# A change to a kernel

A Trainium2 kernel in raw Bass. Each change is traced through the code before it is run; then its result is given, and at the end why.

## The inputs

From the reference program:

~~~python
kernel_name = 'mk_early_fusion_d1_tok_img1024_r4_9833e4'
~~~

The reference program's inputs, by name, type and shape:

~~~text
x: float32 [32, 3, 96, 96]
txt: float32 [32, 32, 256]
L0_tok_W: float32 [768, 256]
L0_tok_b: float32 [256]
L0_tok_cls_token: float32 [1, 1, 256]
L0_tok_pos_embedding: float32 [1, 37, 256]
L0_tok_gamma: float32 [256]
L0_tok_beta: float32 [256]
L0_attn_Wq: float32 [256, 1024]
L0_attn_Wk: float32 [256, 1024]
L0_attn_Wv: float32 [256, 1024]
L0_attn_Wo: float32 [1024, 256]
L0_attn_rel_bias_table: float32 [32, 16]
L0_ffn_gate_w: float32 [256, 8]
L0_ffn_Wu: float32 [8, 256, 64]
L0_ffn_Wv: float32 [8, 256, 64]
L0_ffn_Wo: float32 [8, 64, 256]
~~~

## The kernel

This version passes the check below. Parts that the changes do not touch are left out, as marked.

~~~python
from contextlib import ExitStack
import numpy as np
import concourse.bass as bass
from concourse import mybir
F32 = mybir.dt.float32
F32R = mybir.dt.float32r
ALU = mybir.AluOpType
ACT = mybir.ActivationFunctionType
AX = mybir.AxisListType
P = 128
BATCH, CHAN, IMG, PATCH = 32, 3, 96, 16
SIDE = IMG // PATCH
NPATCH = SIDE * SIDE
NTOK = NPATCH + 1
NTXT = 32
S = NTOK + NTXT
SP = S + 1
D = 256
KD = D // P
PDIM = CHAN * PATCH * PATCH
KT = PDIM // P
HEADS, DH = 16, 64
PAIRS = HEADS // 2
HALF = PAIRS // 2
GB = 4
GROUPS = BATCH // GB
COLS = GB * SP
PCOLS = GB * NPATCH
E, R = 8, 64
FT = E * R // P
SLOTS = 2 * PAIRS
NREL = 2 * S - 1
BUCKETS = 32
EPS = 1e-5
SCALE = DH ** -0.5
PIECE = 768
TOP2_STEPS = 11
def fillers(n):
    return {
        0: [("B", "woa", 1)],
        1: [("B", "wob", 0)],
        2: [("B", "wob", 1)],
        3: [("F", "tok", 0), ("B", "aback", 0)],
        4: [("F", "tok", 1), ("B", "aback", 1)],
        5: [("F", "tback", 0), ("F", "tback", 1)],
        7: [("B", "xb", 0), ("B", "xb", 1)],
        8: [("B", "logit", 0), ("B", "u", 0), ("B", "v", 0)],
        9: [("B", "u", 1), ("B", "v", 1)],
        10: [("B", "u", 2), ("B", "v", 2)],
        11: [("B", "u", 3), ("B", "v", 3), ("B", "wT", 0), ("F", "xf", 0), ("F", "xf", 1)],
        12: [("A", "woa", 0), ("B", "mix", 0), ("B", "mix", 1), ("B", "mix", 2), ("B", "mix", 3)],
        13: [("B", "down", 0)],
        14: [("B", "down", 1)],
        15: [("B", "yback", 0), ("B", "yback", 1)],
    }.get(n, [])
def projections(n):
    if n % 2 == 1:
        return [("q", (n + 5) // 2), ("k", (n + 5) // 2)]
    return [("vback", (n + 2) // 2), ("vT", (n + 4) // 2)]
def exists(g, off):
    return not isinstance(g, int) or 0 <= g + off < GROUPS
def slot_jobs(g, n):
    off = {"F": 1, "A": 0, "B": -1}
    fill = [(k, i) for side, k, i in fillers(n) if exists(g, off[side])]
    proj = [(k, p) for k, p in projections(n) if exists(g, p // PAIRS)]
    return fill, proj
def body_jobs(g):
    return [j for n in range(SLOTS) for part in slot_jobs(g, n) for j in part]
SIDED = ("tok", "xf", "xb", "q", "k", "vback", "logit", "wT")
LOOP_FROM, LOOP_TO = 1, GROUPS - 1
BODY_LIST = {g: body_jobs(g) for g in range(-1, GROUPS + 1)}
BODY_BASE = {g: sum(len(BODY_LIST[b]) for b in range(-1, g)) for g in range(-1, GROUPS + 1)}
PER_BODY = len(BODY_LIST[LOOP_FROM])
SIDED_BASE = {g: sum(k in SIDED for b in range(-1, g) for k, _ in BODY_LIST[b]) for g in range(-1, GROUPS + 1)}
SIDED_PER_BODY = sum(k in SIDED for k, _ in BODY_LIST[LOOP_FROM])
assert PER_BODY % 2 == 0
class Job:
    def __init__(self, g, kind, i, off=0):
        if isinstance(g, int):
            body, g = g + off, 0
            at = BODY_LIST[body].index((kind, i))
            number, sided = BODY_BASE[body] + at, SIDED_BASE[body]
        else:
            body, back = LOOP_FROM, LOOP_FROM - off
            at = BODY_LIST[body].index((kind, i))
            number, sided = BODY_BASE[body] + at - PER_BODY * back, SIDED_BASE[body] - SIDED_PER_BODY * back
        sided += sum(k in SIDED for k, _ in BODY_LIST[body][:at + 1])
        self.bank = number % 2
        self.number = g * PER_BODY + number
        self.before = g * (PER_BODY // 2) + number // 2
        self.sided = g * SIDED_PER_BODY + sided
def projected(g, kind, p):
    early = p < {"q": 3, "k": 3, "vT": 2, "vback": 1}[kind]
    return Job(g, kind, p + PAIRS, -1) if early else Job(g, kind, p)
def alive(g, m):
    return not isinstance(g, int) or 0 <= SLOTS * g + m < SLOTS * GROUPS
def at_least(eng, semaphore, value):
    if not isinstance(value, int) or value > 0:
        eng.wait_ge(semaphore, value)
def build(nc, xp, txt, wtok, btok, cls, pos, gamma, beta, wqkv, wo, table, gatew, wup, wdown, onehot, out):
    with ExitStack() as ctx:
        def sb(name, shape, dt=F32):
            return ctx.enter_context(nc.sbuf_tensor(name, shape, dt))
        def pb(name):
            return ctx.enter_context(nc.psum_tensor(name, [P, 2, 512], F32))
        def sem(name):
            return ctx.enter_context(nc.semaphore(name))
        def pair_of(name, shape):
            return [sb(f"{name}_hi", shape, F32R), sb(f"{name}_lo", shape, F32R)]
        Wtok = pair_of("Wtok", [P, KT, D])
# ... lines 111 to 116 left out
        ident = sb("ident", [P, P])
        select = sb("select", [E, FT, P], F32R)
        earlier = sb("earlier", [P, E, E])
# ... lines 120 to 124 left out
        bias = sb("bias", [S, HEADS, S])
# ... lines 126 to 133 left out
        XT = pair_of("XT", [P, KD, GB, SP])
        XB = pair_of("XB", [P, KD, GB, SP])
        ln = {k: dict(st=sb(f"st_{k}", [S, GB, 6]), mv=sb(f"mv_{k}", [S, GB, 2]), ve=sb(f"ve_{k}", [S, GB]),
                      rs=sb(f"rs_{k}", [S, GB]), nm=sb(f"nm_{k}", [S, GB])) for k in ("tok", "front", "back")}
        Q = [pair_of(f"Q{i}", [P, GB, SP]) for i in range(2)]
        K = [sb(f"K{i}", [P, GB, 2, SP], F32R) for i in range(2)]
        vT = sb("vT", [P, GB, SP])
        V = [pair_of(f"V{i}", [S, GB, P]) for i in range(2)]
        prob = sb("prob", [S, 4, 4, S])
# ... lines 143 to 145 left out
        PT = [sb(f"PT{i}", [S, 2, 2, 2, SP], F32R) for i in range(2)]
# ... lines 147 to 151 left out
        logit = sb("logit", [S, GB, E])
        above = sb("above", [S, GB, E, E])
        same = sb("same", [S, GB, E, E])
# ... lines 155 to 160 left out
        wT = pair_of("wT", [E, GB, SP])
# ... lines 162 to 167 left out
        clsb = h_res[0:NTOK, 0, :]
        onehot_sb = h_mid[0:BUCKETS, 0, 0:NREL]
        table_sb = h_mid[0:BUCKETS, 1, 0:HEADS]
        psS, psT, psC, psD = pb("psS"), pb("psT"), pb("psC"), pb("psD")
        consts_loaded = sem("consts_loaded")
        masks_ready = sem("masks_ready")
        masks_made = sem("masks_made")
# ... lines 175 to 182 left out
        bias_done = sem("bias_done")
        bias_ready = sem("bias_ready")
        dense_done = sem("dense_done")
        taken = [sem("even_bank_taken"), sem("odd_bank_taken")]
        side_a = sem("side_a")
        scores_done, scores_a, bias_added, scores_summed = map(sem, ("scores_done", "scores_a", "bias_added", "scores_summed"))
        max_ready, shifted, exp_done, sum_ready, recip_ready, probs_ready = map(
            sem, ("max_ready", "shifted", "exp_done", "sum_ready", "recip_ready", "probs_ready"))
        probsT_done, probsT_hi, probsT_lo = map(sem, ("probsT_done", "probsT_hi", "probsT_lo"))
# ... lines 192 to 198 left out
        tanh_ready, s_hi, s_lo = map(sem, ("tanh_ready", "s_hi", "s_lo"))
        def part(w, *index):
            return [t[(slice(None), *index)] for t in w]
        tok_pieces = [(wtok[:, 3 * i:3 * i + 3, :], *part(Wtok, slice(3 * i, 3 * i + 3))) for i in range(2)]
# ... lines 203 to 212 left out
        FIRST = 3
        split_slot = {(-1, 2): 3, (-1, 6): 4, (-1, 9): 5, (-1, 11): 6}
        split_slot.update({(0, n): 7 + n for n in range(len(pieces) - 7)})
        def staged(i):
            shape = pieces[i][1].shape
            v = stage[:, i % 2, 0:int(np.prod(shape[1:]))]
            if len(shape) == 3:
                return v.rearrange("p (a b) -> p a b", a=shape[1])
            return v.rearrange("p (a b c) -> p a b c", a=shape[1], b=shape[2])
        def images(ap):
            return ap.rearrange("p (b s) -> p b s", b=GB)
        def rows(ap):
            return ap.rearrange("p (b e) -> p b e", b=2)
# ... lines 226 to 228 left out
            def load_piece(i):
                if i >= 2:
                    sp.wait_ge(piece_split, i - 1)
                sp.dma_start(staged(i), pieces[i][0]).then_inc(piece_loaded[i % 2], 16)
            def group_of(t, first, count):
                return t[first:first + count] if isinstance(first, int) else t[bass.ds(first, count)]
# ... lines 235 to 284 left out
        def _(pe):
            def three(out_ap, w, x, first, last):
                pe.matmul(out_ap, w[0], x[0], start=first, stop=False)
                pe.matmul(out_ap, w[0], x[1], start=False, stop=False)
                return pe.matmul(out_ap, w[1], x[0], start=False, stop=last)
            def wait_taken(*jobs, before=None):
                for job in {job.bank: job for job in jobs if not before or job.bank != before.bank}.values():
                    pe.wait_ge(taken[job.bank], job.before + 1)
            def dense(g, kind, i):
# ... lines 294 to 355 left out
                elif kind == "mix":
                    wait_taken(Job(g, "wT", 0), before=job)
                    pe.matmul(ps[:, 0:COLS], select[:, i, :], wT[0][:, :, :], start=True, stop=False)
                    mm = pe.matmul(ps[:, 0:COLS], select[:, i, :], wT[1][:, :, :], start=False, stop=True)
                elif kind == "down":
                    pe.wait_ge(s_lo, g * FT)
                    for t in range(FT):
                        mm = three(ps[:, 0:COLS], [w[:, t, P * i:P * i + P] for w in Wdown],
                                   [x[:, t, :] for x in sT], t == 0, t == FT - 1)
                mm.then_inc(dense_done, 1)
            def scores(g, m):
                p = m // 2
                if m % 2 == 0:
                    wait_taken(projected(g, "q", p), projected(g, "k", p))
                at_least(pe, scores_summed, g * SLOTS + m)
                for b in range(2):
                    img, at = 2 * (m % 2) + b, 256 * b
                    for h in range(2):
                        r = slice(DH * h, DH * h + DH)
                        pe.matmul(psS[0:S, h, at:at + 2 * SP], Q[p % 2][0][r, img, 0:S], K[p % 2][r, img, :, :],
                                  start=True, stop=False)
                        mm = pe.matmul(psS[0:S, h, at + SP:at + 2 * SP], Q[p % 2][1][r, img, 0:S],
                                       K[p % 2][r, img, 0, :], start=False, stop=True)
                mm.then_inc(scores_done, 1)
            def probs_transposed(g, m):
                pe.wait_ge(probs_ready, g * SLOTS + (m + 1))
                at_least(pe, probsT_lo, g * SLOTS + (m - 1))
                for b in range(2):
                    for h in range(2):
                        at = SP * (2 * b + h)
                        mm = pe.transpose(psT[0:S, m % 2, at:at + S], prob[:, m % 4, 2 * h + b, :], ident[0:S, 0:S])
                mm.then_inc(probsT_done, 1)
            def context(g, m):
                p = m // 2
                if m % 2 == 0:
                    wait_taken(projected(g, "vback", p))
                pe.wait_ge(probsT_lo, g * SLOTS + (m + 1))
                at_least(pe, ctx_summed, g * SLOTS + m)
                for b in range(2):
                    img = 2 * (m % 2) + b
                    pe.matmul(psC[:, b, 0:4 * SP], V[p % 2][0][:, img, :], PT[m % 2][:, b, :, :, :],
                              start=True, stop=False)
                    mm = pe.matmul(psC[:, b, 2 * SP:4 * SP], V[p % 2][1][:, img, :], PT[m % 2][:, b, 0, :, :],
                                   start=False, stop=True)
                mm.then_inc(ctx_done, 1)
# ... lines 401 to 440 left out
        def _(act):
            def piece(i):
                act.wait_ge(piece_loaded[i % 2], 16 * (i // 2 + 1))
                act.copy(pieces[i][1], staged(i)).then_inc(piece_hi, 1)
            def dense(g, kind, i):
                if kind in ("tback", "wob", "aback", "yback", "v", "mix"):
                    return
                job = Job(g, kind, i)
                ps = psD[:, job.bank, :]
                act.wait_ge(dense_done, job.number + 1)
                if kind == "tok":
                    if i == 1:
                        last = Job(g, "tok", 0)
                        act.wait_ge(taken[last.bank], last.before + 1)
                    act.copy(tok_a[:], ps[:, 0:PCOLS]).then_inc(side_a, 1)
                elif kind in ("xf", "xb"):
                    act.copy((XT if kind == "xf" else XB)[0][:, i, :, 0:S],
                             images(ps[:, 0:COLS])[:, :, 0:S]).then_inc(side_a, 1)
                elif kind == "q":
                    at_least(act, scores_done, g * SLOTS + (2 * i - 2))
                    act.copy(Q[i % 2][0][:, :, :], images(ps[:, 0:COLS])).then_inc(side_a, 1)
                elif kind == "k":
                    act.copy(K[i % 2][:, :, 0, :], images(ps[:, 0:COLS])).then_inc(side_a, 1)
                elif kind == "vT":
                    act.copy(vT[:, :, :], images(ps[:, 0:COLS])).then_inc(taken[job.bank], 1)
                elif kind == "vback":
                    at_least(act, ctx_done, g * SLOTS + (2 * i - 2))
                    act.copy(V[i % 2][0][:, :, :], images(ps[0:S, :])).then_inc(side_a, 1)
                elif kind == "woa":
                    if isinstance(g, int) and g == 0 and i == 0:
                        act.wait_ge(piece_split, len(pieces))
                    act.copy(wo_part[:, i, :], ps[:, 0:COLS]).then_inc(taken[job.bank], 1)
                elif kind == "down":
                    act.copy(aT[:, i, :, :], images(ps[:, 0:COLS])).then_inc(taken[job.bank], 1)
                elif kind == "logit":
                    act.copy(logit_a[:], images(ps[0:S, 0:2 * E * GB])[:, :, 0:E]).then_inc(side_a, 1)
                elif kind == "u":
                    if i > 0:
                        last = Job(g, "u", i - 1)
                        act.wait_ge(taken[last.bank], last.before + 1)
                    act.activation(th[:], ps[:, 0:COLS], ACT.Tanh, scale=0.5).then_inc(tanh_ready, 1)
                elif kind == "wT":
                    act.copy(wT[0][:, :, 0:S], images(ps[0:E, 0:COLS])[:, :, 0:S]).then_inc(side_a, 1)
            def normalise(g, kind, off, src):
                act.wait_ge(ln_shift[kind], g + (off + 1))
                for b in range(GB):
                    last = act.activation(xn[:, b, :], src[:, b, :], ACT.Identity,
                                          bias=ln[kind]["nm"][:, b:b + 1], scale=ln[kind]["rs"][:, b:b + 1])
                last.then_inc(ln_out[kind], 1)
            def body(g):
                static = isinstance(g, int)
                for n in range(SLOTS):
                    fill, proj = slot_jobs(g, n)
                    if alive(g, n + 3):
                        m = n + 3
                        act.wait_ge(scores_done, g * SLOTS + (m + 1))
                        act.activation(prob[:, m % 4, :, :],
                                       psS[0:S, :, :].rearrange("p h (b c) -> p (h b) c", b=2)[:, :, 0:S],
                                       ACT.Copy, scale=SCALE).then_inc(scores_a, 1)
                    if alive(g, n + 2):
                        m = n + 2
                        act.wait_ge(shifted, g * SLOTS + (m + 1))
                        act.activation(prob[:, m % 4, :, :], prob[:, m % 4, :, :], ACT.Exp).then_inc(exp_done, 1)
                    for kind, i in fill[:1]:
                        dense(g, kind, i)
                    if alive(g, n):
                        m = n
                        act.wait_ge(probsT_done, g * SLOTS + (m + 1))
                        at_least(act, ctx_done, g * SLOTS + (m - 1))
                        act.copy(PT[m % 2][:, :, 0, :, 0:S],
                                 psT[0:S, m % 2, 0:4 * SP].rearrange("p (b h c) -> p b h c", b=2, h=2)[:, :, :, 0:S])\
                           .then_inc(probsT_hi, 1)
                    for kind, i in fill[1:]:
                        dense(g, kind, i)
                    if n == 10 and exists(g, -1):
                        act.wait_ge(top2_step, g * TOP2_STEPS + (5 - TOP2_STEPS))
                        act.activation(gate[:], gate[:], ACT.Exp).then_inc(logit_exp, 1)
                    if alive(g, n - 1):
                        m = n - 1
                        act.wait_ge(ctx_done, g * SLOTS + (m + 1))
                        at_least(act, ctx_summed, g * SLOTS + m)
                        act.copy(ctx_a[:, :, :], psC[:, :, 0:2 * SP]).then_inc(ctx_a_ready, 1)
                    for kind, i in proj:
                        dense(g, kind, i)
                    if n == 0 and exists(g, 1):
                        act.wait_ge(x_loaded, g * 16 + 32)
                        act.copy(x_pix[:, :, 0, :], x_raw[:, :, :]).then_inc(x_hi, 1)
                    if n == 6 and exists(g, -1):
                        normalise(g, "back", -1, h_res)
                    if n == 10 and exists(g, 1):
                        normalise(g, "front", 1, h_new)
                    if n == 12 and exists(g, -1):
                        for t in range(FT):
                            job = Job(g, "mix", t)
                            act.wait_ge(taken[job.bank], job.before + 1)
                            act.copy(sT[0][:, t, :], act_f[:, t, :]).then_inc(s_hi, 1)
                    if n % 2 == 0 and alive(g, n - 1):
                        m = n - 1
                        p = (m // 2) % PAIRS
                        act.wait_ge(ctx_summed, g * SLOTS + (m + 1))
                        act.copy(ctxT[0][:, p, :], ctx_f[:, p % 2, :, :].rearrange("p b s -> p (b s)")).then_inc(ctx_hi, 1)
                    if static and (g, n) in split_slot:
                        piece(split_slot[g, n])
# ... lines 544 to 558 left out
        def _(dve):
            def lo_part(lo, full, hi):
                return dve.tensor_tensor(lo, full, hi.bitcast(F32), ALU.subtract)
            def piece(i):
                dve.wait_ge(piece_hi, i + 1)
                lo_part(pieces[i][2], staged(i), pieces[i][1]).then_inc(piece_split, 1)
            def dense(g, kind, i):
                if kind in ("vT", "woa", "down"):
                    return
                job = Job(g, kind, i)
                ps = psD[:, job.bank, :]
                free = taken[job.bank]
                if kind in SIDED:
                    dve.wait_ge(side_a, job.sided)
                else:
                    dve.wait_ge(dense_done, job.number + 1)
                if kind == "tok":
                    dve.tensor_tensor(images(tokT[:, i, 0:GB * NTOK])[:, :, 1:NTOK], images(ps[:, PCOLS:2 * PCOLS]), images(tok_a[:]),
                                      ALU.add).then_inc(free, 1)
                elif kind == "tback":
                    at_least(dve, mid_loaded, g * 16 + 16)
                    dve.tensor_tensor(h_new[0:NTOK, 2 * i:2 * i + 2, :], rows(ps[0:NTOK, :]),
                                      posb[:].unsqueeze(1).to_broadcast((NTOK, 2, D)), ALU.add).then_inc(free, 1)
                elif kind in ("xf", "xb"):
                    X = XT if kind == "xf" else XB
                    lo_part(X[1][:, i, :, 0:S], images(ps[:, 0:COLS])[:, :, 0:S], X[0][:, i, :, 0:S]).then_inc(free, 1)
                elif kind == "q":
                    lo_part(Q[i % 2][1][:, :, :], images(ps[:, 0:COLS]), Q[i % 2][0][:, :, :]).then_inc(free, 1)
                elif kind == "k":
                    lo_part(K[i % 2][:, :, 1, :], images(ps[:, 0:COLS]), K[i % 2][:, :, 0, :]).then_inc(free, 1)
                elif kind == "vback":
                    lo_part(V[i % 2][1][:, :, :], images(ps[0:S, :]), V[i % 2][0][:, :, :]).then_inc(free, 1)
                elif kind == "wob":
                    first = Job(g, "woa", 0, -1) if i == 0 else Job(g, "woa", 1)
                    dve.wait_ge(taken[first.bank], first.before + 1)
                    dve.tensor_tensor(aT[:, i, :, :], images(ps[:, 0:COLS]), images(wo_part[:, i, :]),
                                      ALU.add).then_inc(free, 1)
                elif kind == "aback":
                    dve.wait_ge(res_loaded, g * 16)
                    res = h_res[:, 2 * i:2 * i + 2, :]
                    dve.tensor_tensor(res, rows(ps[0:S, :]), res, ALU.add).then_inc(free, 1)
                elif kind == "yback":
                    dve.tensor_tensor(y[:, 2 * i:2 * i + 2, :], rows(ps[0:S, :]), h_res[:, 2 * i:2 * i + 2, :],
                                      ALU.add).then_inc(free, 1)
                elif kind == "logit":
                    dve.tensor_tensor(logit[:], images(ps[0:S, 0:2 * E * GB])[:, :, E:2 * E], logit_a[:],
                                      ALU.add).then_inc(free, 1)
                elif kind == "u":
                    dve.wait_ge(tanh_ready, g * FT + (i + 1 - FT))
                    dve.scalar_tensor_tensor(act_f[:, i, :], th[:], 1.0, ps[:, 0:COLS], ALU.add, ALU.mult).then_inc(free, 1)
                elif kind == "v":
                    before = Job(g, "u", i)
                    dve.wait_ge(taken[before.bank], before.before + 1)
                    dve.tensor_tensor(act_f[:, i, :], ps[:, 0:COLS], act_f[:, i, :], ALU.mult).then_inc(free, 1)
                elif kind == "wT":
                    lo_part(wT[1][:, :, 0:S], images(ps[0:E, 0:COLS])[:, :, 0:S], wT[0][:, :, 0:S]).then_inc(free, 1)
                elif kind == "mix":
                    dve.tensor_tensor(act_f[:, i, :], ps[:, 0:COLS], act_f[:, i, :], ALU.mult).then_inc(free, 1)
            def statistics(g, kind, off, src, n_rows):
                t = ln[kind]
                for b in range(GB):
                    dve.bn_stats(t["st"][0:n_rows, b, :], src[0:n_rows, b, :])
                dve.drain()
                for b in range(GB):
                    last = dve.bn_aggr(t["mv"][0:n_rows, b, :], t["st"][0:n_rows, b, :])
                last.then_inc(ln_aggr[kind], 1)
                dve.wait_ge(ln_aggr[kind], g + (off + 1))
                dve.tensor_scalar(t["ve"][0:n_rows, :], t["mv"][0:n_rows, :, 1], EPS, None, ALU.add).then_inc(ln_var[kind], 1)
            def shift_of(g, kind, off):
                t = ln[kind]
                dve.wait_ge(ln_rstd[kind], g + (off + 1))
                dve.scalar_tensor_tensor(t["nm"][:, :], t["mv"][:, :, 0], -1.0, t["rs"][:, :],
                                         ALU.mult, ALU.mult).then_inc(ln_shift[kind], 1)
            def top2(g, part_no):
                def step(k):
                    dve.wait_ge(top2_step, g * TOP2_STEPS + (k - TOP2_STEPS))
                four = (S, GB, E, E)
                if part_no == 0:
                    job = Job(g, "logit", 0)
                    dve.wait_ge(taken[job.bank], job.before + 1)
                    of_e = logit[:].unsqueeze(3).to_broadcast(four)
                    of_other = logit[:].unsqueeze(2).to_broadcast(four)
                    dve.tensor_tensor(above[:], of_other, of_e, ALU.is_gt).then_inc(top2_step, 1)
                    dve.tensor_tensor(same[:], of_other, of_e, ALU.is_equal).then_inc(top2_step, 1)
                    dve.tensor_reduce(top[:], logit[:], AX.X, ALU.max).then_inc(top2_step, 1)
                    step(2)
                    dve.tensor_tensor(same[:].rearrange("p b e f -> p b (e f)"), same[:].rearrange("p b e f -> p b (e f)"),
                                      earlier[0:S].rearrange("p e f -> p (e f)").unsqueeze(1).to_broadcast((S, GB, E * E)),
                                      ALU.mult).then_inc(top2_step, 1)
                    step(3)
                    dve.tensor_tensor(gate[:], logit[:], top[:].unsqueeze(2).to_broadcast((S, GB, E)),
                                      ALU.subtract).then_inc(top2_step, 1)
                    step(4)
                    dve.tensor_tensor(above[:], above[:], same[:], ALU.add).then_inc(top2_step, 1)
                    step(6)
                    dve.tensor_reduce(rank[:], above[:], AX.X, ALU.add).then_inc(top2_step, 1)
                    step(7)
                    dve.tensor_scalar(keep[:], rank[:], 1.5, None, ALU.is_lt).then_inc(top2_step, 1)
                else:
                    step(8)
                    dve.wait_ge(logit_exp, g + 0)
                    dve.tensor_tensor(gate[:], gate[:], keep[:], ALU.mult).then_inc(top2_step, 1)
                    step(9)
                    dve.tensor_reduce(wsum[:], gate[:], AX.X, ALU.add).then_inc(top2_step, 1)
                    step(10)
                    dve.reciprocal(wrec[:], wsum[:]).then_inc(top2_step, 1)
                    step(11)
                    dve.scalar_tensor_tensor(gate[:], gate[:], 0.5, wrec[:].unsqueeze(2).to_broadcast((S, GB, E)),
                                             ALU.mult, ALU.mult).then_inc(gate_ready, 1)
            def body(g):
                static = isinstance(g, int)
                for n in range(SLOTS):
                    fill, proj = slot_jobs(g, n)
                    if n == 6 and exists(g, -1):
                        shift_of(g, "back", -1)
                    if n == 10 and exists(g, 1):
                        shift_of(g, "front", 1)
                    if alive(g, n + 2):
                        m = n + 2
                        dve.wait_ge(exp_done, g * SLOTS + (m + 1))
                        dve.tensor_reduce(sm[:, m % 4, :], prob[:, m % 4, :, :], AX.X, ALU.add).then_inc(sum_ready, 1)
                    for kind, i in fill[:1]:
                        dense(g, kind, i)
                    if alive(g, n + 2):
                        m = n + 2
                        dve.wait_ge(sum_ready, g * SLOTS + (m + 1))
                        dve.reciprocal(rc[:, m % 4, :], sm[:, m % 4, :]).then_inc(recip_ready, 1)
                    if alive(g, n + 3):
                        m = n + 3
                        dve.wait_ge(bias_added, g * SLOTS + (m + 1))
                        dve.scalar_tensor_tensor(
                            prob[:, m % 4, :, :],
                            psS[0:S, :, :].rearrange("p h (b c) -> p (h b) c", b=2)[:, :, SP:SP + S],
                            SCALE, prob[:, m % 4, :, :], ALU.mult, ALU.add).then_inc(scores_summed, 1)
                    if alive(g, n):
                        m = n
                        dve.wait_ge(probsT_hi, g * SLOTS + (m + 1))
                        lo_part(PT[m % 2][:, :, 1, :, 0:S],
                                psT[0:S, m % 2, 0:4 * SP].rearrange("p (b h c) -> p b h c", b=2, h=2)[:, :, :, 0:S],
                                PT[m % 2][:, :, 0, :, 0:S]).then_inc(probsT_lo, 1)
                    if alive(g, n + 3):
                        m = n + 3
                        dve.wait_ge(scores_summed, g * SLOTS + (m + 1))
                        dve.tensor_reduce(mx[:, m % 4, :], prob[:, m % 4, :, :], AX.X, ALU.max).then_inc(max_ready, 1)
                    for kind, i in fill[1:]:
                        dense(g, kind, i)
                    if alive(g, n - 1):
                        m = n - 1
                        p, img = (m // 2) % PAIRS, 2 * (m % 2)
                        dve.wait_ge(ctx_a_ready, g * SLOTS + (m + 1))
                        at_least(dve, ctx_lo, g * PAIRS + (m // 2 - 1))
                        for h in range(2):
                            r = slice(DH * h, DH * h + DH)
                            last = dve.tensor_tensor(ctx_f[r, p % 2, img:img + 2, :],
                                                     psC[r, :, SP * (2 + h):SP * (3 + h)],
                                                     ctx_a[r, :, SP * h:SP * h + SP], ALU.add)
                        last.then_inc(ctx_summed, 1)
                    for kind, i in proj:
                        dense(g, kind, i)
                    if exists(g, -1):
                        if n == 4:
                            last = Job(g, "aback", 1)
                            dve.wait_ge(taken[last.bank], last.before + 1)
                            statistics(g, "back", -1, h_res, S)
                        if n == 9:
                            top2(g, 0)
                        if n == 10:
                            top2(g, 1)
                    if exists(g, 1):
                        if n == 5:
                            last = Job(g, "tback", 1)
                            dve.wait_ge(taken[last.bank], last.before + 1)
                            statistics(g, "tok", 1, h_new, NTOK)
                        if n == 6:
                            t = ln["tok"]
                            for b in range(GB):
                                last = dve.scalar_tensor_tensor(h_new[0:NTOK, b, :], h_new[0:NTOK, b, :],
                                                                t["mv"][0:NTOK, b, 0:1], gammab[:], ALU.subtract, ALU.mult)
                            last.then_inc(tok_gamma, 1)
                        if n == 7:
                            t = ln["tok"]
# ... lines 740 to 753 left out
            dve.wait_ge(consts_loaded, 16 * 8)
            dve.tensor_tensor(posb[:], posb[:], clsb, ALU.add).then_inc(posb_ready, 1)
            dve.wait_ge(gate_hi, 1)
            lo_part(Wgate[:, :, 1, :], gate_f[:, :, :], Wgate[:, :, 0, :]).then_inc(gate_split, 1)
            dve.wait_ge(bias_done, 1)
            for c in range(3):
                lo, hi = 32 * c, min(32 * c + 32, S)
                last = dve.tensor_copy(bias[:, :, lo:hi], (psS, psT, psC)[c][0:S, 0, 0:HEADS * (hi - lo)]
                                       .rearrange("p (k h) -> p h k", h=HEADS))
            last.then_inc(bias_ready, 1)
            dve.wait_ge(posb_ready, 1)
            dve.wait_ge(pads_zero, 1)
# ... lines 766 to 774 left out
        def _(pool):
            def power(g, kind, off, n_rows):
                t = ln[kind]
                pool.wait_ge(ln_var[kind], g + (off + 1))
                pool.tensor_tensor(t["rs"][0:n_rows, :], t["ve"][0:n_rows, :], minus_half[0:n_rows, :],
                                   ALU.pow).then_inc(ln_rstd[kind], 1)
            def body(g):
                for n in range(SLOTS):
                    if alive(g, n + 2):
                        m = n + 2
                        pool.wait_ge(max_ready, g * SLOTS + (m + 1))
                        pr = prob[:, m % 4, :, :]
                        pool.tensor_tensor(pr, pr, mx[:, m % 4, :].unsqueeze(2).to_broadcast((S, 4, S)),
                                           ALU.subtract).then_inc(shifted, 1)
                    if alive(g, n + 3):
                        m = n + 3
                        p = (m // 2) % PAIRS
                        pool.wait_ge(scores_a, g * SLOTS + (m + 1))
                        pr = prob[:, m % 4, :, :].rearrange("p (h b) k -> p h b k", h=2)
                        pool.tensor_tensor(pr, pr, bias[:, 2 * p:2 * p + 2, :].unsqueeze(2).to_broadcast((S, 2, 2, S)),
                                           ALU.add).then_inc(bias_added, 1)
                    if alive(g, n + 1):
                        m = n + 1
                        pool.wait_ge(recip_ready, g * SLOTS + (m + 1))
                        pr = prob[:, m % 4, :, :]
                        pool.tensor_tensor(pr, pr, rc[:, m % 4, :].unsqueeze(2).to_broadcast((S, 4, S)),
                                           ALU.mult).then_inc(probs_ready, 1)
                    if n % 2 == 0 and alive(g, n - 1):
                        m = n - 1
                        p = (m // 2) % PAIRS
                        pool.wait_ge(ctx_hi, g * PAIRS + (m // 2 + 1))
                        pool.tensor_tensor(ctxT[1][:, p, :], ctx_f[:, p % 2, :, :].rearrange("p b s -> p (b s)"),
                                           ctxT[0][:, p, :].bitcast(F32), ALU.subtract).then_inc(ctx_lo, 1)
                    if n == 1 and exists(g, 1):
                        pool.wait_ge(x_hi, g + 2)
                        pool.tensor_tensor(x_pix[:, :, 1, :], x_raw[:, :, :], x_pix[:, :, 0, :].bitcast(F32),
                                           ALU.subtract).then_inc(x_split, 1)
                    if n == 5 and exists(g, -1):
                        power(g, "back", -1, S)
                    if n == 6 and exists(g, 1):
                        power(g, "tok", 1, NTOK)
                    if n == 9 and exists(g, 1):
                        power(g, "front", 1, S)
                    if n == 12 and exists(g, -1):
                        for t in range(FT):
                            pool.wait_ge(s_hi, g * FT + (t + 1 - FT))
                            pool.tensor_tensor(sT[1][:, t, :], act_f[:, t, :], sT[0][:, t, :].bitcast(F32),
                                               ALU.subtract).then_inc(s_lo, 1)
            pool.memset(ident[:], 0.0).then_inc(masks_ready, 1)
            pool.memset(select_f, 0.0).then_inc(masks_ready, 1)
            pool.memset(earlier[:], 1.0).then_inc(masks_ready, 1)
            pool.memset(minus_half[:], -0.5)
            for t in (*XT, *XB, *wT, *PT, tokT):
                last = pool.memset(t[:] if t is tokT else t[:].bitcast(F32), 0.0)
            last.then_inc(pads_zero, 1)
            pool.wait_ge(masks_ready, 3)
            pool.affine_select(out=ident[:], in_=ident[:], compare_op=ALU.not_equal, fill=1.0, base=0,
                               pattern=[[-1, P]], channel_multiplier=1).then_inc(masks_made, 1)
# ... lines 833 to 853 left out
def kernel(**inputs):
# ... lines 855 to 880 left out
    args = [nc.dram_tensor(k, v.shape, F32, kind="ExternalInput").ap() for k, v in arrays.items()]
    out = nc.dram_tensor("out", (BATCH, S, D), F32, kind="ExternalOutput").ap()
# ... lines 883 to 886 left out
~~~

## The check

Each version is built for the chip and then run in the instruction-level simulator with its race detector on. The run must end, and the outputs must be finite and agree with the reference within bounds. A version can fail by a data race, a semaphore race, a deadlock, NaN or inf, wrong values, a read of memory that it has not written, or a refusal by the build. The simulator fills memory that was never written with NaN and refuses most reads of bytes that still belong to an earlier tile.

## Change 1, to the kernel above

~~~diff
--- before.py
+++ after.py
@@ -40,15 +40,16 @@
         0: [("B", "woa", 1)],
         1: [("B", "wob", 0)],
         2: [("B", "wob", 1)],
-        3: [("F", "tok", 0), ("B", "aback", 0)],
-        4: [("F", "tok", 1), ("B", "aback", 1)],
+        3: [("F", "tok", 0), ("B", "aback", 0), ("B", "aback", 1)],
+        4: [("F", "tok", 1)],
         5: [("F", "tback", 0), ("F", "tback", 1)],
-        7: [("B", "xb", 0), ("B", "xb", 1)],
-        8: [("B", "logit", 0), ("B", "u", 0), ("B", "v", 0)],
-        9: [("B", "u", 1), ("B", "v", 1)],
-        10: [("B", "u", 2), ("B", "v", 2)],
-        11: [("B", "u", 3), ("B", "v", 3), ("B", "wT", 0), ("F", "xf", 0), ("F", "xf", 1)],
-        12: [("A", "woa", 0), ("B", "mix", 0), ("B", "mix", 1), ("B", "mix", 2), ("B", "mix", 3)],
+        6: [("B", "xb", 0), ("B", "xb", 1)],
+        7: [("B", "logit", 0), ("B", "u", 0), ("B", "v", 0)],
+        8: [("B", "u", 1), ("B", "v", 1)],
+        9: [("B", "u", 2), ("B", "v", 2)],
+        10: [("B", "u", 3), ("B", "v", 3), ("B", "wT", 0)],
+        11: [("F", "xf", 0), ("F", "xf", 1), ("B", "mix", 0), ("B", "mix", 1)],
+        12: [("A", "woa", 0), ("B", "mix", 2), ("B", "mix", 3)],
         13: [("B", "down", 0)],
         14: [("B", "down", 1)],
         15: [("B", "yback", 0), ("B", "yback", 1)],
@@ -67,28 +68,26 @@
 def body_jobs(g):
     return [j for n in range(SLOTS) for part in slot_jobs(g, n) for j in part]
 SIDED = ("tok", "xf", "xb", "q", "k", "vback", "logit", "wT")
+BANKS = 3
 LOOP_FROM, LOOP_TO = 1, GROUPS - 1
 BODY_LIST = {g: body_jobs(g) for g in range(-1, GROUPS + 1)}
-BODY_BASE = {g: sum(len(BODY_LIST[b]) for b in range(-1, g)) for g in range(-1, GROUPS + 1)}
-PER_BODY = len(BODY_LIST[LOOP_FROM])
-SIDED_BASE = {g: sum(k in SIDED for b in range(-1, g) for k, _ in BODY_LIST[b]) for g in range(-1, GROUPS + 1)}
-SIDED_PER_BODY = sum(k in SIDED for k, _ in BODY_LIST[LOOP_FROM])
-assert PER_BODY % 2 == 0
+def count_in(jobs, bank=None, sided=False):
+    return sum((bank is None or at % BANKS == bank) and (not sided or kind in SIDED) for at, (kind, _) in enumerate(jobs))
 class Job:
     def __init__(self, g, kind, i, off=0):
-        if isinstance(g, int):
-            body, g = g + off, 0
-            at = BODY_LIST[body].index((kind, i))
-            number, sided = BODY_BASE[body] + at, SIDED_BASE[body]
-        else:
-            body, back = LOOP_FROM, LOOP_FROM - off
-            at = BODY_LIST[body].index((kind, i))
-            number, sided = BODY_BASE[body] + at - PER_BODY * back, SIDED_BASE[body] - SIDED_PER_BODY * back
-        sided += sum(k in SIDED for k, _ in BODY_LIST[body][:at + 1])
-        self.bank = number % 2
-        self.number = g * PER_BODY + number
-        self.before = g * (PER_BODY // 2) + number // 2
-        self.sided = g * SIDED_PER_BODY + sided
+        static = isinstance(g, int)
+        body = g + off if static else LOOP_FROM
+        at = BODY_LIST[body].index((kind, i))
+        self.bank = at % BANKS
+        def total(upto, **which):
+            before = sum(count_in(BODY_LIST[b], **which) for b in range(-1, body)) + count_in(BODY_LIST[body][:upto], **which)
+            if static:
+                return before
+            per_body = count_in(BODY_LIST[LOOP_FROM], **which)
+            return g * per_body + (before - per_body * (LOOP_FROM - off))
+        self.number = total(at)
+        self.before = total(at, bank=self.bank)
+        self.sided = total(at + 1, sided=True)
 def projected(g, kind, p):
     early = p < {"q": 3, "k": 3, "vT": 2, "vback": 1}[kind]
     return Job(g, kind, p + PAIRS, -1) if early else Job(g, kind, p)
@@ -101,8 +100,8 @@
     with ExitStack() as ctx:
         def sb(name, shape, dt=F32):
             return ctx.enter_context(nc.sbuf_tensor(name, shape, dt))
-        def pb(name):
-            return ctx.enter_context(nc.psum_tensor(name, [P, 2, 512], F32))
+        def pb(name, banks):
+            return ctx.enter_context(nc.psum_tensor(name, [P, banks, 512], F32))
         def sem(name):
             return ctx.enter_context(nc.semaphore(name))
         def pair_of(name, shape):
@@ -136,7 +135,7 @@
         ln = {k: dict(st=sb(f"st_{k}", [S, GB, 6]), mv=sb(f"mv_{k}", [S, GB, 2]), ve=sb(f"ve_{k}", [S, GB]),
                       rs=sb(f"rs_{k}", [S, GB]), nm=sb(f"nm_{k}", [S, GB])) for k in ("tok", "front", "back")}
         Q = [pair_of(f"Q{i}", [P, GB, SP]) for i in range(2)]
-        K = [sb(f"K{i}", [P, GB, 2, SP], F32R) for i in range(2)]
+        K = [pair_of(f"K{i}", [P, GB, SP]) for i in range(2)]
         vT = sb("vT", [P, GB, SP])
         V = [pair_of(f"V{i}", [S, GB, P]) for i in range(2)]
         prob = sb("prob", [S, 4, 4, S])
@@ -168,7 +167,7 @@
         clsb = h_res[0:NTOK, 0, :]
         onehot_sb = h_mid[0:BUCKETS, 0, 0:NREL]
         table_sb = h_mid[0:BUCKETS, 1, 0:HEADS]
-        psS, psT, psC, psD = pb("psS"), pb("psT"), pb("psC"), pb("psD")
+        psS, psT, psC, psD = pb("psS", 2), pb("psT", 1), pb("psC", 2), pb("psD", BANKS)
         consts_loaded = sem("consts_loaded")
         masks_ready = sem("masks_ready")
         masks_made = sem("masks_made")
@@ -183,9 +182,9 @@
         bias_done = sem("bias_done")
         bias_ready = sem("bias_ready")
         dense_done = sem("dense_done")
-        taken = [sem("even_bank_taken"), sem("odd_bank_taken")]
+        taken = [sem(f"bank{i}_taken") for i in range(BANKS)]
         side_a = sem("side_a")
-        scores_done, scores_a, bias_added, scores_summed = map(sem, ("scores_done", "scores_a", "bias_added", "scores_summed"))
+        scores_done, scores_summed = map(sem, ("scores_done", "scores_summed"))
         max_ready, shifted, exp_done, sum_ready, recip_ready, probs_ready = map(
             sem, ("max_ready", "shifted", "exp_done", "sum_ready", "recip_ready", "probs_ready"))
         probsT_done, probsT_hi, probsT_lo = map(sem, ("probsT_done", "probsT_hi", "probsT_lo"))
@@ -358,8 +357,9 @@
                     pe.matmul(ps[:, 0:COLS], select[:, i, :], wT[0][:, :, :], start=True, stop=False)
                     mm = pe.matmul(ps[:, 0:COLS], select[:, i, :], wT[1][:, :, :], start=False, stop=True)
                 elif kind == "down":
-                    pe.wait_ge(s_lo, g * FT)
                     for t in range(FT):
+                        if i == 0:
+                            pe.wait_ge(s_lo, g * FT + (t + 1 - FT))
                         mm = three(ps[:, 0:COLS], [w[:, t, P * i:P * i + P] for w in Wdown],
                                    [x[:, t, :] for x in sT], t == 0, t == FT - 1)
                 mm.then_inc(dense_done, 1)
@@ -367,23 +367,21 @@
                 p = m // 2
                 if m % 2 == 0:
                     wait_taken(projected(g, "q", p), projected(g, "k", p))
-                at_least(pe, scores_summed, g * SLOTS + m)
+                at_least(pe, scores_summed, g * SLOTS + (m - 1))
                 for b in range(2):
-                    img, at = 2 * (m % 2) + b, 256 * b
+                    img = 2 * (m % 2) + b
                     for h in range(2):
-                        r = slice(DH * h, DH * h + DH)
-                        pe.matmul(psS[0:S, h, at:at + 2 * SP], Q[p % 2][0][r, img, 0:S], K[p % 2][r, img, :, :],
-                                  start=True, stop=False)
-                        mm = pe.matmul(psS[0:S, h, at + SP:at + 2 * SP], Q[p % 2][1][r, img, 0:S],
-                                       K[p % 2][r, img, 0, :], start=False, stop=True)
+                        r, at = slice(DH * h, DH * h + DH), SP * (2 * h + b)
+                        mm = three(psS[0:S, m % 2, at:at + SP], [q[r, img, 0:S] for q in Q[p % 2]],
+                                   [k[r, img, :] for k in K[p % 2]], True, True)
                 mm.then_inc(scores_done, 1)
             def probs_transposed(g, m):
                 pe.wait_ge(probs_ready, g * SLOTS + (m + 1))
-                at_least(pe, probsT_lo, g * SLOTS + (m - 1))
+                at_least(pe, probsT_lo, g * SLOTS + m)
                 for b in range(2):
                     for h in range(2):
                         at = SP * (2 * b + h)
-                        mm = pe.transpose(psT[0:S, m % 2, at:at + S], prob[:, m % 4, 2 * h + b, :], ident[0:S, 0:S])
+                        mm = pe.transpose(psT[0:S, 0, at:at + S], prob[:, m % 4, 2 * h + b, :], ident[0:S, 0:S])
                 mm.then_inc(probsT_done, 1)
             def context(g, m):
                 p = m // 2
@@ -460,7 +458,7 @@
                     at_least(act, scores_done, g * SLOTS + (2 * i - 2))
                     act.copy(Q[i % 2][0][:, :, :], images(ps[:, 0:COLS])).then_inc(side_a, 1)
                 elif kind == "k":
-                    act.copy(K[i % 2][:, :, 0, :], images(ps[:, 0:COLS])).then_inc(side_a, 1)
+                    act.copy(K[i % 2][0][:, :, :], images(ps[:, 0:COLS])).then_inc(side_a, 1)
                 elif kind == "vT":
                     act.copy(vT[:, :, :], images(ps[:, 0:COLS])).then_inc(taken[job.bank], 1)
                 elif kind == "vback":
@@ -491,16 +489,10 @@
                 static = isinstance(g, int)
                 for n in range(SLOTS):
                     fill, proj = slot_jobs(g, n)
-                    if alive(g, n + 3):
-                        m = n + 3
-                        act.wait_ge(scores_done, g * SLOTS + (m + 1))
-                        act.activation(prob[:, m % 4, :, :],
-                                       psS[0:S, :, :].rearrange("p h (b c) -> p (h b) c", b=2)[:, :, 0:S],
-                                       ACT.Copy, scale=SCALE).then_inc(scores_a, 1)
                     if alive(g, n + 2):
                         m = n + 2
                         act.wait_ge(shifted, g * SLOTS + (m + 1))
-                        act.activation(prob[:, m % 4, :, :], prob[:, m % 4, :, :], ACT.Exp).then_inc(exp_done, 1)
+                        act.activation(prob[:, m % 4, :, :], prob[:, m % 4, :, :], ACT.Exp, scale=SCALE).then_inc(exp_done, 1)
                     for kind, i in fill[:1]:
                         dense(g, kind, i)
                     if alive(g, n):
@@ -508,11 +500,11 @@
                         act.wait_ge(probsT_done, g * SLOTS + (m + 1))
                         at_least(act, ctx_done, g * SLOTS + (m - 1))
                         act.copy(PT[m % 2][:, :, 0, :, 0:S],
-                                 psT[0:S, m % 2, 0:4 * SP].rearrange("p (b h c) -> p b h c", b=2, h=2)[:, :, :, 0:S])\
+                                 psT[0:S, 0, 0:4 * SP].rearrange("p (b h c) -> p b h c", b=2, h=2)[:, :, :, 0:S])\
                            .then_inc(probsT_hi, 1)
                     for kind, i in fill[1:]:
                         dense(g, kind, i)
-                    if n == 10 and exists(g, -1):
+                    if n == 9 and exists(g, -1):
                         act.wait_ge(top2_step, g * TOP2_STEPS + (5 - TOP2_STEPS))
                         act.activation(gate[:], gate[:], ACT.Exp).then_inc(logit_exp, 1)
                     if alive(g, n - 1):
@@ -525,12 +517,12 @@
                     if n == 0 and exists(g, 1):
                         act.wait_ge(x_loaded, g * 16 + 32)
                         act.copy(x_pix[:, :, 0, :], x_raw[:, :, :]).then_inc(x_hi, 1)
-                    if n == 6 and exists(g, -1):
+                    if n == 5 and exists(g, -1):
                         normalise(g, "back", -1, h_res)
                     if n == 10 and exists(g, 1):
                         normalise(g, "front", 1, h_new)
-                    if n == 12 and exists(g, -1):
-                        for t in range(FT):
+                    if n in (11, 12) and exists(g, -1):
+                        for t in range(2 * (n - 11), 2 * (n - 10)):
                             job = Job(g, "mix", t)
                             act.wait_ge(taken[job.bank], job.before + 1)
                             act.copy(sT[0][:, t, :], act_f[:, t, :]).then_inc(s_hi, 1)
@@ -585,7 +577,7 @@
                 elif kind == "q":
                     lo_part(Q[i % 2][1][:, :, :], images(ps[:, 0:COLS]), Q[i % 2][0][:, :, :]).then_inc(free, 1)
                 elif kind == "k":
-                    lo_part(K[i % 2][:, :, 1, :], images(ps[:, 0:COLS]), K[i % 2][:, :, 0, :]).then_inc(free, 1)
+                    lo_part(K[i % 2][1][:, :, :], images(ps[:, 0:COLS]), K[i % 2][0][:, :, :]).then_inc(free, 1)
                 elif kind == "vback":
                     lo_part(V[i % 2][1][:, :, :], images(ps[0:S, :]), V[i % 2][0][:, :, :]).then_inc(free, 1)
                 elif kind == "wob":
@@ -669,7 +661,7 @@
                 static = isinstance(g, int)
                 for n in range(SLOTS):
                     fill, proj = slot_jobs(g, n)
-                    if n == 6 and exists(g, -1):
+                    if n == 5 and exists(g, -1):
                         shift_of(g, "back", -1)
                     if n == 10 and exists(g, 1):
                         shift_of(g, "front", 1)
@@ -685,16 +677,18 @@
                         dve.reciprocal(rc[:, m % 4, :], sm[:, m % 4, :]).then_inc(recip_ready, 1)
                     if alive(g, n + 3):
                         m = n + 3
-                        dve.wait_ge(bias_added, g * SLOTS + (m + 1))
-                        dve.scalar_tensor_tensor(
-                            prob[:, m % 4, :, :],
-                            psS[0:S, :, :].rearrange("p h (b c) -> p (h b) c", b=2)[:, :, SP:SP + S],
-                            SCALE, prob[:, m % 4, :, :], ALU.mult, ALU.add).then_inc(scores_summed, 1)
+                        p = (m // 2) % PAIRS
+                        dve.wait_ge(scores_done, g * SLOTS + (m + 1))
+                        dve.tensor_tensor(
+                            prob[:, m % 4, :, :].rearrange("p (h b) k -> p h b k", h=2),
+                            psS[0:S, m % 2, 0:4 * SP].rearrange("p (h b k) -> p h b k", h=2, b=2)[:, :, :, 0:S],
+                            bias[:, 2 * p:2 * p + 2, :].unsqueeze(2).to_broadcast((S, 2, 2, S)),
+                            ALU.add).then_inc(scores_summed, 1)
                     if alive(g, n):
                         m = n
                         dve.wait_ge(probsT_hi, g * SLOTS + (m + 1))
                         lo_part(PT[m % 2][:, :, 1, :, 0:S],
-                                psT[0:S, m % 2, 0:4 * SP].rearrange("p (b h c) -> p b h c", b=2, h=2)[:, :, :, 0:S],
+                                psT[0:S, 0, 0:4 * SP].rearrange("p (b h c) -> p b h c", b=2, h=2)[:, :, :, 0:S],
                                 PT[m % 2][:, :, 0, :, 0:S]).then_inc(probsT_lo, 1)
                     if alive(g, n + 3):
                         m = n + 3
@@ -716,13 +710,13 @@
                     for kind, i in proj:
                         dense(g, kind, i)
                     if exists(g, -1):
-                        if n == 4:
+                        if n == 3:
                             last = Job(g, "aback", 1)
                             dve.wait_ge(taken[last.bank], last.before + 1)
                             statistics(g, "back", -1, h_res, S)
+                        if n == 8:
+                            top2(g, 0)
                         if n == 9:
-                            top2(g, 0)
-                        if n == 10:
                             top2(g, 1)
                     if exists(g, 1):
                         if n == 5:
@@ -758,8 +752,8 @@
             dve.wait_ge(bias_done, 1)
             for c in range(3):
                 lo, hi = 32 * c, min(32 * c + 32, S)
-                last = dve.tensor_copy(bias[:, :, lo:hi], (psS, psT, psC)[c][0:S, 0, 0:HEADS * (hi - lo)]
-                                       .rearrange("p (k h) -> p h k", h=HEADS))
+                last = dve.tensor_scalar(bias[:, :, lo:hi], (psS, psT, psC)[c][0:S, 0, 0:HEADS * (hi - lo)]
+                                         .rearrange("p (k h) -> p h k", h=HEADS), 1 / SCALE, None, ALU.mult)
             last.then_inc(bias_ready, 1)
             dve.wait_ge(posb_ready, 1)
             dve.wait_ge(pads_zero, 1)
@@ -786,13 +780,6 @@
                         pr = prob[:, m % 4, :, :]
                         pool.tensor_tensor(pr, pr, mx[:, m % 4, :].unsqueeze(2).to_broadcast((S, 4, S)),
                                            ALU.subtract).then_inc(shifted, 1)
-                    if alive(g, n + 3):
-                        m = n + 3
-                        p = (m // 2) % PAIRS
-                        pool.wait_ge(scores_a, g * SLOTS + (m + 1))
-                        pr = prob[:, m % 4, :, :].rearrange("p (h b) k -> p h b k", h=2)
-                        pool.tensor_tensor(pr, pr, bias[:, 2 * p:2 * p + 2, :].unsqueeze(2).to_broadcast((S, 2, 2, S)),
-                                           ALU.add).then_inc(bias_added, 1)
                     if alive(g, n + 1):
                         m = n + 1
                         pool.wait_ge(recip_ready, g * SLOTS + (m + 1))
@@ -809,14 +796,14 @@
                         pool.wait_ge(x_hi, g + 2)
                         pool.tensor_tensor(x_pix[:, :, 1, :], x_raw[:, :, :], x_pix[:, :, 0, :].bitcast(F32),
                                            ALU.subtract).then_inc(x_split, 1)
-                    if n == 5 and exists(g, -1):
+                    if n == 4 and exists(g, -1):
                         power(g, "back", -1, S)
                     if n == 6 and exists(g, 1):
                         power(g, "tok", 1, NTOK)
                     if n == 9 and exists(g, 1):
                         power(g, "front", 1, S)
-                    if n == 12 and exists(g, -1):
-                        for t in range(FT):
+                    if n in (11, 12) and exists(g, -1):
+                        for t in range(2 * (n - 11), 2 * (n - 10)):
                             pool.wait_ge(s_hi, g * FT + (t + 1 - FT))
                             pool.tensor_tensor(sT[1][:, t, :], act_f[:, t, :], sT[0][:, t, :].bitcast(F32),
                                                ALU.subtract).then_inc(s_lo, 1)
~~~

### Trace

1. The hunks, in order.
- `fillers`: `aback 1` moves to slot 3; `xb`, `logit`, `u`, `v`, `wT` move one slot earlier; `mix` is split over slots 11 and 12.
- `Job`: `bank = at % 3` within a body, with counts per bank.
- `pb`: takes a bank count. psS 2, psT 1, psC 2, psD 3.
- `K`: becomes a hi/lo pair. `taken`: three semaphores. `scores_a` and `bias_added` disappear.
- PE: `down` waits per `t`; `scores` uses bank `m % 2`; transposes use psT bank 0.
- ACT: the score copy goes; `SCALE` moves into Exp; the gate Exp, back normalise and sT copies move.
- DVE: adds bias straight from psS, scales `bias` by `1 / SCALE`, and moves statistics, shift and top2.
- Pool: the bias add goes; `power` and the sT lo parts move.

2. Space. PSUM is 2+1+2+3 = 8 banks, the exact total. K keeps its bytes. `SP` = 70, so four score blocks end at column 280 of 512. Each fp32r block starts on a multiple of 70 and is 70 wide.

3. Job counts. Middle-body slots hold 3,3,3,5,3,4,4,5,4,4,5,6,5,3,3,4 jobs, 64 in all, so the banks hold 22, 21 and 21. Job 63 and the next job 0 both use bank 0; counts are kept per bank, so that is harmless. For `off=0` in bodies 1 to 6, `total` adds whole-body counts exactly. Each bank's increments stay in turn if the PE waits for `before` ahead of each write; that line is left out.

4. Does `off=-1` name the right bank for symbolic g=1? Body 0 lacks the 25 "B" jobs, so it has 39 jobs and other positions, while the symbolic branch uses body 1's list.
- `q 10` and `k 10`: body 1 positions 62, 63 (banks 2, 0); in body 0 they are 37, 38 (banks 1, 2). The q wait becomes T2 + 20 - 21 + 1 = T2, where T2 is all bank-2 jobs through body 0. That includes `k 10`, whose DVE op follows the one of `q 10` in a FIFO. Covered.
- `woa 0`: position 49 (bank 1) against 30 (bank 0). The wait, taken[1] >= T1 - 4, misses it. But `wob 0` is job 3, bank 0, whose PE write follows every earlier bank-0 release; `dense_done` carries that to DVE.
- `vback 8`: 58 (bank 1) against 35 (bank 2). The named wait misses it too, but `context` also waits `probsT_lo` for m=16, which DVE issues after its `vback 8` op.
- `vT 9`: 59 against 36 (bank 0). Job 0 of body 1 takes bank 0 before `vback 1`, so position 36 has been released.
The names are wrong at g=1, yet each use has another order, and no value exceeds what body 0 supplies. No hang comes from this.

5. psS reuse. `at_least(pe, scores_summed, g * SLOTS + (m - 1))` means score m-2 was read, the previous user of bank `m % 2`. At m=2 it asks 1, at m=17 it asks 16. DVE reads one bank while PE fills the other, and ACT no longer touches psS.

6. Do the two heads collide within a bank? `r` covers partitions 0–63 or 64–127, so the heads use different row groups. Before, `h` chose the bank; now both heads write `psS[0:S, m % 2, ...]` back to back. The Trainium skill's PSUM page says that two TensorE writes from different row tiles in one bank × quadrant can raise `PSUM_COLLISION` on silicon. TensorE's own page says that matmuls start and complete in program order. Columns are disjoint, and the four groups open one after another, so no `first_mm` clears a group still adding. Whether the simulator models row-tile overlap cannot be read from the code. This stays the main exposure.

7. `prob` slots. DVE at slot n writes `prob[(n+3) % 4]`, last read by transpose n-1. DVE waited `probsT_hi` for n-1 in slot n-1, and ACT raised it after `probsT_done`. The removed waits: `scores_done` is now waited by DVE itself; `scores_a` and `bias_added` guarded steps that no longer exist. Max still waits `scores_summed`.

8. Operands and arithmetic. The new `tensor_tensor` has one PSUM input and one SBUF input, which is legal for VectorE. `(s + bias/SCALE - max) * SCALE` inside Exp equals the old exponent. `bias` is now written and read by DVE; its first read follows `scores_done` 1. PE's wait for `bias_ready` before reusing psS lies in left-out lines, but psS was already reused after the bias copy.

9. psT with one bank. Transpose m waits `probsT_lo >= m`, so m-1 was read by both ACT and DVE, since DVE's lo part follows `probsT_hi`. The three bias copies use index 0 only, so psT needs no second bank there.

10. Moved chain. `aback` in DVE slot 3, statistics at its end, Pool power slot 4, DVE shift at slot 5's start, ACT normalise late in slot 5, `xb` in slot 6. `xn` is overwritten at n=10 after ACT handled `xb`. Logit slot 7, top2 part 0 slot 8, Exp and part 1 slot 9, `wT` slot 10, `mix` from slot 11. Every producer is earlier.

11. sT. ACT and Pool handle t=0,1 at n=11 and t=2,3 at n=12. In body 1 `down 0` waits 1, 2, 3, 4 on `s_lo`, the last equal to the old `g * FT`; `down 1` follows in PE order. ACT rewrites sT only after taking the previous `down` results.

12. K. ACT writes `K[i % 2][0]` after its `q` copy, which waited `scores_done` 2i-2, covering pair i-2. DVE fills the lo tile after `side_a`, and all 70 columns are written.

13. Weighing. No certain failure emerged. The riskiest access is the pair of heads in one psS bank, where program order on the matmul queue is the closing argument and row-tile overlap the doubt. Second is the g=1 bank naming, closed by bank-0 reuse and DVE order. A pass is the likelier forecast, with a PSUM conflict report as the main alternative.

Verdict before the run: it passes the check (chance of passing: 66 in 100).

### Result

The version failed with a data race.

~~~text
PsumBankConflict: PSUM bank conflict (core 0): PE WRITE(psS) and the earlier PE WRITE(psS) both use PSUM bank 0, partitions 0-31, and nothing orders them: the earlier instruction is PE instruction #130 and engine PE is only synchronized with PE instructions through #121. PSUM collision: two Tensor Engine matmuls from different row tiles (stationary operands at SBUF partitions 0 and 64, tiling mode 64x128) write the same PSUM bank quadrant (partitions 0-68 and 0-68) without ordering. The PE array runs different row tiles of one tiling mode concurrently; on trn2 this is NRT error 1004 (PSUM_COLLISION) at 4 or more fp32 columns per matmul and silently wrong sums at 1-2 columns.
Prior Instruction I-351 :  PE Matmult out=[dt.float32@psS_set:[[1024, 69], [1, 70]]] in=[dt.float32r@K0_hi_set:[[280, 64], [1, 70]], dt.float32r@Q0_lo_set:[[280, 64], [1, 69]]] start_tensor_calc=False stop_tensor_calc=True tile_size=(64, 128) tile_position=(0, 0) 
Current Instruction I-352 :  PE Matmult out=[dt.float32@psS_set+140:[[1024, 69], [1, 70]]] in=[dt.float32r@K0_hi_set+17920:[[280, 64], [1, 70]], dt.float32r@Q0_hi_set+17920:[[280, 64], [1, 69]]] start_tensor_calc=True stop_tensor_calc=False tile_size=(64, 128) tile_position=(64, 0) 
~~~

## Trying a fix

Step 6 found this fault: #130 (I-351) is head 0's last matmul for image 0, row tile 0, and I-352 is head 1's first, row tile 64, both in psS bank 0. A completion wait between the heads orders them and keeps one bank per `m % 2`.

~~~diff
--- before.py
+++ after.py
@@ -185,5 +185,5 @@
         taken = [sem(f"bank{i}_taken") for i in range(BANKS)]
         side_a = sem("side_a")
-        scores_done, scores_summed = map(sem, ("scores_done", "scores_summed"))
+        scores_done, scores_summed, head_done = map(sem, ("scores_done", "scores_summed", "head_done"))
         max_ready, shifted, exp_done, sum_ready, recip_ready, probs_ready = map(
             sem, ("max_ready", "shifted", "exp_done", "sum_ready", "recip_ready", "probs_ready"))
@@ -369,11 +369,13 @@
                     wait_taken(projected(g, "q", p), projected(g, "k", p))
                 at_least(pe, scores_summed, g * SLOTS + (m - 1))
-                for b in range(2):
-                    img = 2 * (m % 2) + b
-                    for h in range(2):
+                for h in range(2):
+                    if h == 1:
+                        pe.wait_ge(head_done, g * SLOTS + (m + 1))
+                    for b in range(2):
+                        img = 2 * (m % 2) + b
                         r, at = slice(DH * h, DH * h + DH), SP * (2 * h + b)
                         mm = three(psS[0:S, m % 2, at:at + SP], [q[r, img, 0:S] for q in Q[p % 2]],
                                    [k[r, img, :] for k in K[p % 2]], True, True)
-                mm.then_inc(scores_done, 1)
+                    mm.then_inc(scores_done if h == 1 else head_done, 1)
             def probs_transposed(g, m):
                 pe.wait_ge(probs_ready, g * SLOTS + (m + 1))
~~~

Both images of head 0 finish before `head_done` lets head 1 write, and `scores_summed` orders the bank's next use. The new count rises once per `m`, as `scores_done` does, and head 0 never waits on head 1, so no deadlock follows. Columns and sums stay the same. The failure came early in the run, so a later race over three psD banks or the moved slots may still be hidden. A pass is somewhat likelier. Chance of passing: 70 in 100.

The patched version passed the check.

The run confirms that a completion wait between the heads removes the conflict, and that the three psD banks and moved slots pass too; the patched version was not run on a chip. The patch cures the fault and keeps one bank per `m % 2`. It gives up any overlap of the two heads' matmuls within one `m`. "head 0 never waits on head 1" holds only within one `m`: `scores_summed` makes head 0 wait for head 1 of unit `m - 2`.

## Why change 1 failed

The deciding rule is in the message and on the Trainium skill's PSUM page: different row tiles may not write one bank at the same time, and software must order them. Disjoint columns do not help. In the starting kernel `psS[0:S, h, at:at + 2 * SP]` gave each head its own bank.

The fault is real on silicon: the PSUM page measured error 1004 at 4 or more fp32 columns per matmul, and each of these matmuls writes 70.

The trace in hindsight. Step 6 found the pair of writes and cited the rule, then set against it that matmuls "start and complete in program order". It also left "Whether the simulator models row-tile overlap" open. Order of start and of completion does not keep two matmuls from overlapping: the TensorE page's row-tiling section shows tiles starting about 4 ns apart and running together. `r`, `m % 2` in the bank index and the absence of a wait inside the `h` loop were enough to forecast this conflict. Step 13 repeated the error by calling program order "the closing argument".

Step 6's point about `first_mm` leans on the same program order: I-352 has `start_tensor_calc=True` and may run beside I-351, which may still be adding in that bank, so opening the groups one after another does not settle it. Step 3's job counts hold on a recount: 64 jobs, split 22, 21, 21. Step 4's g=1 bank naming is unchanged in the patched version.

To carry over. When a change lets matmuls from different row tiles (here stationary operands that start at partitions 0 and 64) write the same quadrant of one PSUM bank, check for a wait on the earlier one's completion between them; disjoint columns and TensorE's program order do not separate row tiles.
